# A change to a kernel

A Trainium2 kernel in raw Bass. Each change is traced through the code before it is run; then its result is given, and at the end why.

## The inputs

From the reference program:

~~~python
kernel_name = 'mk_perceiver_d2_seqx_r8_f1fff7'
~~~

The reference program's inputs, by name, type and shape:

~~~text
x: float32 [2, 128, 256]
ctx_2048: float32 [2, 2048, 256]
mask_BxS2_bk0: bool [2, 2048]
L0_attn_A_log: float32 [256, 16]
L0_attn_D: float32 [256]
L0_attn_W_xproj: float32 [288, 256]
L0_ffn_W: float32 [256, 256]
L0_ffn_bias: float32 [256]
L0_ffn_rw1: float32 [64, 256]
L0_ffn_rb1: float32 [64]
L0_ffn_rw2: float32 [32, 64]
L0_ffn_rb2: float32 [32]
L0_ffn_A: float32 [16, 16, 256]
L0_ffn_B: float32 [16, 256, 16]
L0_ffn_gates: float32 [16]
L1_attn_Wq: float32 [256, 2048]
L1_attn_bq: float32 [2048]
L1_attn_Wc: float32 [256, 1]
L1_attn_bc: float32 [1]
L1_attn_Wk: float32 [256, 128]
L1_attn_bk: float32 [128]
L1_attn_Wv: float32 [256, 128]
L1_attn_bv: float32 [128]
L1_attn_Wlk: float32 [256, 2048]
L1_attn_blk: float32 [2048]
L1_attn_Wlv: float32 [256, 2048]
L1_attn_blv: float32 [2048]
L1_attn_qn_w: float32 [128]
L1_attn_kn_w: float32 [128]
L1_attn_sink_k: float32 [16, 128]
L1_attn_sink_v: float32 [16, 128]
L1_attn_Wo: float32 [2048, 256]
L1_attn_bo: float32 [256]
L1_ffn_W1: float32 [8, 256, 512]
L1_ffn_b1: float32 [8, 512]
L1_ffn_W2: float32 [8, 512, 512]
L1_ffn_b2: float32 [8, 512]
L1_ffn_W3: float32 [8, 512, 256]
L1_ffn_b3: float32 [8, 256]
L1_ffn_Wg: float32 [256, 8]
L1_ffn_bg: float32 [8]
~~~

## The kernel

This version passes the check below. Parts that the changes do not touch are left out, as marked.

~~~python
import math
from contextlib import ExitStack
import numpy as np
import concourse.bass as bass
from concourse import mybir
F32 = mybir.dt.float32
F32R = mybir.dt.float32r
BF16 = mybir.dt.bfloat16
U32 = mybir.dt.uint32
U8 = mybir.dt.uint8
ALU = mybir.AluOpType
ACT = mybir.ActivationFunctionType
X_AXIS = mybir.AxisListType.X
P = 128
NB = 2
D = 256
KD = D // P
KEYS = 2048
NCH = KEYS // P
H0, HD0 = 16, 16
HPG = 4
NHG = H0 // HPG
NG = NB * NHG
HALF_K = KEYS // 2
REP = 12
PARTS = 6
QROWS = PARTS * HD0
SROWS = QROWS + 2
VW = 32
MASKED0 = -10000.0
HIDE = -1.0e30
NS = 16
MAX_AT = [0, 0, 1, 2, 3, 4, 4, 5, 6, 7, 8, 8, 9, 10, 11, 12]
SPREAD_AT = [(5, c) for c in range(8, 15)] + [(6, c) for c in (0, 1, *range(4, 11))]
NE0, RANK, HID0 = 16, 16, 64
NH, HD, BLK, NC = 16, 128, 16, 8
SW = P + NC + 1
ROPE = 64
HALF = ROPE // 2
PROJECTIONS = ([(0, j, n) for j in range(2) for n in range(4)] + [(0, 2, 0), (0, 2, 1)]
               + [(1, j, n) for j in range(2) for n in range(4)] + [(0, 2, 2), (0, 2, 3)] + [(1, 2, n) for n in range(4)])
NE, FF = 8, 512
MF = FF // P
W1, W2, W3 = KD * FF, MF * FF, MF * D
RAW = 4
def view(region, start, words, dtype=F32):
    part = region[:, start:start + words]
    return part if dtype == F32 else part.bitcast(dtype)
def perceiver_program(nc, io, out):
    ctx = ExitStack()
    sems = {}
    with ctx:
        def sb(name, shape, dt=F32):
            return ctx.enter_context(nc.sbuf_tensor(name, shape, dt))
        def S(name):
            if name not in sems:
                sems[name] = ctx.enter_context(nc.semaphore(name))
            return sems[name]
        with nc.sbuf_tensor("reg_a", [P, 16384], F32) as reg_a, nc.sbuf_tensor("reg_b", [P, 26112], F32) as reg_b:
            pass
        part_a = sb("part_a", [P, 16384], F32R)
        part_b = sb("part_b", [P, 26112], F32R)
        ctxT = reg_a[:, 0:8192].rearrange("p (b h k) -> p b h k", b=NB, h=KD)
        ctxN = reg_a[:, 8192:16384].rearrange("p (b c d) -> p b c d", b=NB, c=NCH)
        kS = [view(reg_b, 4096 * i, 4096, BF16).rearrange("p (j k) -> p j k", j=HPG) for i in range(3)]
        ctxK = reg_a[:, 0:8192].rearrange("p (b j k) -> p b j k", b=NB, j=HPG)
        part_at = [((reg_b, 12288), (reg_b, 14336), (reg_b, 16384)), ((reg_a, 0), (reg_a, 2048), (reg_b, 18432))]
        ks3 = [[view(r, a, 2048, BF16).rearrange("p (j k) -> p j k", j=HPG) for r, a in ats] for ats in part_at]
        va = [reg_b[:, 20480 + 2048 * i:20480 + 2048 * (i + 1)].rearrange("p (c j w) -> p c j w", c=NCH, j=HPG)
              for i in range(2)]
        pT = [reg_b[:, 24576 + 512 * i:24576 + 512 * (i + 1)] for i in range(3)]
        bc_row = [reg_b[:, a:a + 4096].rearrange("p (n l) -> p n l", n=2 * NS) for a in (12288, 0)]
# ... lines 73 to 77 left out
        p3 = [reg_b[:, 16384 + 2048 * b:16384 + 2048 * (b + 1)] for b in range(NB)]
        p3T = [reg_b[:, 20480 + 2048 * b:20480 + 2048 * (b + 1)].rearrange("p (c q) -> p c q", c=NCH)
               for b in range(NB)]
        roped = reg_b[:, 16384:18432].rearrange("p (h d) -> p h d", h=NH)
# ... lines 82 to 91 left out
        def weights_of(region, at, gap):
            one = region[:, at:at + W1].rearrange("p (k n) -> p k n", k=KD)
            two = region[:, at + gap * W1:at + gap * W1 + W2].rearrange("p (k n) -> p k n", k=MF)
            three = region[:, at + gap * (W1 + W2):at + gap * (W1 + W2) + W3].rearrange("p (k n) -> p k n", k=MF)
            return one, two, three
# ... lines 97 to 144 left out
        rec = [sb(f"rec{b}", [P, H0]) for b in range(NB)]
        o_sb = sb("o_sb", [P, P])
        wx = sb("wx", [P, KD, D + 3 * 2 * NS])
        a_log = sb("a_log", [P, KD, NS])
# ... lines 149 to 202 left out
        ps = ctx.enter_context(nc.psum_tensor("ps", [P, 8, 512], F32))
        score_a = [ps[:, 0:2, :], ps[:, 2:4, :]]
        score_b = [ps[:, 4, :], ps[:, 5, :]]
        def bank(b, i, cols=512):
            return ps[:, 4 * b + i, 0:cols]
        side = ps[:, 6, 256:512]
        def bankb(i):
            return ps[:, i, :].bitcast(BF16)
        block = ctx.enter_context(nc.Block())
        @block.sync
        def _(sp):
            def load(dst, src, name):
                sp.dma_start(dst, src).then_inc(S(name), 16)
# ... lines 216 to 221 left out
            for i in range(3):
                load(kS[i][QROWS:SROWS, :, :], io["ones"].rearrange("r (j k) -> r j k", j=HPG), "ones_in")
            for g in range(NG):
                b, hg = divmod(g, NHG)
                if g >= 3:
                    sp.wait_ge(S("pv_done"), NCH * (g - 2))
                for part, at in enumerate(((0, 3, 5), (1, 4), (2,))):
                    sp.wait_ge(S(f"k{part + 1}_done"), 2 * (b + 1))
                    for t in at:
                        for half in range(2):
                            row = 32 * hg + HD0 * half
                            sp.dma_start(kS[g % 3][HD0 * t:HD0 * (t + 1), :, HALF_K * half:HALF_K * (half + 1)],
                                         ks3[b][part][row:row + HD0, :, :]).then_inc(S(f"kS_in{g % 3}"), 16)
                if g == 0:
                    load(ctxN[:, 0, :, :], io["ctx"][0].rearrange("(c p) d -> p c d", p=P), "ctxN_in0")
# ... lines 237 to 311 left out
        def _(pool):
            def inv_sqrt(t, b):
                pool.wait_ge(S(f"ln_var{b}"), t + 1)
                pool.tensor_tensor(rstd[b][:, :], var_eps[b][:, :], neg_half, ALU.pow).then_inc(S(f"ln_rstd{b}"), 1)
# ... lines 316 to 324 left out
            def state_input(b, h):
                pool.wait_ge(S("dtx_done"), b + 1)
                pool.wait_ge(S("bc_sb"), (8, 20)[b])
                pool.tensor_tensor(state[b][:, h], tmp[b][:, h * P:(h + 1) * P].unsqueeze(1).to_broadcast([P, NS, P]),
                                   bc_row[b][:, 0:NS, :], ALU.mult).then_inc(S("dbx_done"), 1)
            def decay_exponent(h):
                pool.wait_ge(S("ea_done"), 1)
                pool.wait_ge(S("kS_in1"), 16 * REP * 3)
                pool.wait_ge(S("dtx_done"), 1)
                pool.tensor_tensor(decay[0][:, h], dt[0][:, P * h:P * (h + 1)].unsqueeze(1).to_broadcast([P, NS, P]),
                                   ea[:, h, :].unsqueeze(2).to_broadcast([P, NS, P]), ALU.mult)\
                    .then_inc(S("dta_done"), 1)
            for g in range(NG):
                b, hg = divmod(g, NHG)
                if hg == 0:
                    pool.wait_ge(S(f"ctxN_in{b}"), 16)
# ... lines 341 to 359 left out
            def rotated_inv_rms(b, j):
                pool.wait_ge(S("ms_done"), 2 * b + j + 1)
                pool.tensor_tensor(rms[b][:, 16 + 32 * j:32 + 32 * j], rms[b][:, 32 * j:16 + 32 * j],
                                   neg_half.to_broadcast([P, NH]), ALU.pow).then_inc(S("qkrstd_done"), 1)
            def compressed_inv_rms(b):
                pool.wait_ge(S("cms_done"), b + 1)
                pool.tensor_tensor(comp[b][0:NC, 40:41], comp[b][0:NC, 39:40], neg_half[0:NC, :], ALU.pow)\
                    .then_inc(S("crstd_done"), 1)
            def compressed_values(b):
                pool.wait_ge(S("x_done1"), 4)
                pool.wait_ge(S("qkrstd_done"), (2, 4)[b])
                pool.tensor_copy(cvs[32 * b:32 * b + NC, :, :],
                                 ckv[b][:, HD:2 * HD].unsqueeze(1).to_broadcast([NC, NH, HD])).then_inc(S("cvs_done"), 1)
# ... lines 373 to 383 left out
            def round_weights(e, i, name):
                pool.tensor_copy(high[e % 2][i], raw[e % RAW][i]).then_inc(S(name), 1)
# ... lines 386 to 402 left out
        def _(sc):
            steps = [0]
            def link(ins):
                steps[0] += 1
                ins.then_inc(S("act_step"), 1)
                sc.wait_ge(S("act_step"), steps[0])
            def transposed_x(t, b):
                sc.wait_ge(S(f"xT_ps{b}"), t)
                src = side if (t, b) == (1, 0) else bank(b, 0, D)
                sc.copy(xT[b], src.rearrange("p (k q) -> p k q", k=KD)).then_inc(S(f"xT_sb{b}"), 1)
            def key_part1(n):
                b, pair = divmod(n, 2)
                if b == 1:
                    sc.wait_ge(S("k3_done"), 2)
                sc.wait_ge(S(f"ctxK_in{n}"), 16)
                sc.copy(ks3[b][0][:, 2 * pair:2 * pair + 2, :], ctxK[:, b, 2 * pair:2 * pair + 2, :])\
                    .then_inc(S("k1_done"), 1)
            def key_part2(n):
                b, pair = divmod(n, 2)
                sc.wait_ge(S("kres_done"), n + 1)
                sc.copy(ks3[b][1][:, 2 * pair:2 * pair + 2, :], ctxK[:, b, 2 * pair:2 * pair + 2, :])\
                    .then_inc(S("k2_done"), 1)
            key_part1(0)
# ... lines 426 to 428 left out
            for b in range(NB):
                sc.wait_ge(S("qT_ps"), b + 1)
                for i in range(2):
                    sc.copy(qT[b][0:QROWS, 8 * i:8 * i + 8, :],
                            bankb(2 * b + i)[0:QROWS, :].rearrange("p (h q) -> p h q", h=8))\
                        .then_inc(S("qT_sb"), 1)
            def max_rows(g):
                b, hg = divmod(g, NHG)
                sc.wait_ge(S("nmT_ready"), g + 1)
                sc.copy(qT[b][QROWS:SROWS, HPG * hg:HPG * (hg + 1), :],
                        bankb(6)[0:2, 0:HPG * P].rearrange("p (j q) -> p j q", j=HPG)).then_inc(S("nm_rows"), 1)
            key_part1(2)
            key_part1(3)
            def weigh_masked(b):
                sc.wait_ge(S("e_arg"), b + 1)
                sc.activation(e_val[b][:, :], e_arg[b][:, :], ACT.Exp).then_inc(S("e_val"), 1)
            def copy_z(b):
                sc.wait_ge(S("z_ready"), b + 1)
                sc.copy(dt[b][:, :], (side, bank(1, 1, D))[b]).then_inc(S("z_sb"), 1)
            def softplus_exp(b):
                sc.wait_ge(S("z_abs"), b + 1)
                link(sc.activation(tmp[b][:, :], tmp[b][:, :], ACT.Exp, scale=-1.0))
            def softplus_log(b):
                sc.activation(tmp[b][:, :], tmp[b][:, :], ACT.Ln, bias=1.0).then_inc(S("log_done"), 1)
            def bc_copy(b, i):
                sc.wait_ge(S("bc_ps"), 16 * b + i + 1)
                rows = (2, 4)[b]
                src = side if b == 0 else bank(1, 2 + i % 2)
                sc.copy(bc_row[b][:, rows * i:rows * (i + 1), :], src.rearrange("p (n l) -> p n l", n=rows))\
                    .then_inc(S("bc_sb"), 1)
            def decay_exp(b, h):
                sc.wait_ge(S("dta_done"), KD * b + h + 1)
                sc.activation(decay[b][:, h], decay[b][:, h], ACT.Exp, scale=-1.0).then_inc(S("decay_done"), 1)
            def hidden_exp(b):
                sc.wait_ge(S("hid_lin"), b + 1)
                sc.activation(tmp2[b][0:HID0, 0:P], tmp[b][0:HID0, 0:P], ACT.Exp, scale=-1.0)\
                    .then_inc(S("hid_exp"), 1)
            def gap_exp(b):
                sc.wait_ge(S("gap_done"), b + 1)
                sc.activation(small[b][:, 1:2], small[b][:, 0:1], ACT.Exp).then_inc(S("gap_exp"), 1)
            def wxaT(b):
                sc.wait_ge(S("wxaT_ps"), b + 1)
                sc.copy(tmp2[b][:, :], bank(b, 0, D)).then_inc(S("wxaT_sb"), 1)
            def exp3(b):
                sc.wait_ge(S("m3_done"), b + 1)
                sc.activation(p3[b].rearrange("p (i k) -> p i k", i=4), ps[:, 4 * b:4 * b + 4, :], ACT.Exp,
                              bias=m3[b][:, 1:2], scale=1.0 / 16.0, accum_out=m3[b][:, 2:3])\
                    .then_inc(S("p3_done"), 1)
            def p3_columns(b, i):
                sc.wait_ge(S("p3T_ps"), 4 * b + i + 1)
                sc.copy(p3T[b][:, 4 * i:4 * i + 4, :],
                        bank(b, i).rearrange("p (c q) -> p c q", c=4)).then_inc(S("p3T_sb"), 1)
            def state_rates():
                sc.wait_ge(S("ssm_in"), 32)
                sc.activation(ea[:, :, :], a_log[:, :, :], ACT.Exp).then_inc(S("ea_done"), 1)
            beside = {(3, 9): [(state_rates,)], (4, 1): [(weigh_masked, 0)], (4, 10): [(transposed_x, 1, 0)],
                      (4, 12): [(copy_z, 0)], (5, 0): [(softplus_exp, 0)], (5, 1): [(softplus_log, 0)], (6, 2): [(decay_exp, 0, 0)],
                      (6, 6): [(decay_exp, 0, 1)],
                      (7, 11): [(transposed_x, 2, 0)], (7, 13): [(hidden_exp, 0)]}
            for i, (g, c) in enumerate(SPREAD_AT):
                beside.setdefault((g, c + 1), []).append((bc_copy, 0, i))
            max_rows(0)
            for g in range(NG):
                for c in range(NCH):
                    n = NCH * g + c
                    if (g, c) in beside:
                        for step in beside[g, c]:
                            step[0](*step[1:])
                    if g >= 1 and c == 3:
                        sc.wait_ge(S("oT_ready"), g)
                        pb, pg = divmod(g - 1, NHG)
                        sc.copy(o_all[pb][:, pg], ps[:, 6, 0:2 * P].rearrange("p (u j w) -> p u j w", u=2, j=HPG))\
                            .then_inc(S("o_all"), 1)
                    sc.wait_ge(S("score_b"), n + 1)
                    if n >= 3:
                        sc.wait_ge(S("pv_done"), n - 2)
                    sc.activation(pT[n % 3], score_b[n % 2], ACT.Exp).then_inc(S("exp_done"), 1)
                if g + 1 < NG:
                    max_rows(g + 1)
                sc.wait_ge(S("pv_done"), NCH * (g + 1))
                sc.copy(o_sb[:, :], ps[:, 7, 0:P]).then_inc(S("o_sb"), 1)
            sc.wait_ge(S("oT_ready"), NG)
            sc.copy(o_all[1][:, NHG - 1], ps[:, 6, 0:2 * P].rearrange("p (u j w) -> p u j w", u=2, j=HPG))\
                .then_inc(S("o_all"), 1)
            def projected(b, j, quarters=range(4)):
                for n in quarters:
                    sc.wait_ge(S("proj_ps"), PROJECTIONS.index((b, j, n)) + 1)
                    sc.copy((qf, kf, lv)[j][b][:, 4 * n:4 * n + 4, 0:HD],
                            bank(b, n % 2).rearrange("p (h d) -> p h d", h=4)).then_inc(S("proj_sb"), 1)
            def square(b, j):
                sc.wait_ge(S("proj_sb"), PROJECTIONS.index((b, j, 3)) + 1)
                if j == 1:
                    sc.wait_ge(S("q_roped"), b + 1)
                elif b > 0:
                    sc.wait_ge(S("k_roped"), b)
                sc.activation(squares, (qf, kf)[j][b][:, :, 0:HD], ACT.Square).then_inc(S("sq_done"), 1)
            def rotated_columns(b, j):
                for i in range(4):
                    sc.wait_ge(S("qkT_ps"), 8 * b + 4 * j + i + 1)
                    sc.copy((qf, kf)[j][b][:, 4 * i:4 * i + 4, 0:HD],
                            bank(b, 2 + i % 2).rearrange("p (h d) -> p h d", h=4)).then_inc(S("qkT_sb"), 1)
            def block_exp(b):
                sc.wait_ge(S("c_shift"), b + 1)
                sc.activation(ckr[b][0:1, :], ckr[b][0:1, :], ACT.Exp).then_inc(S("c_exp"), 1)
            def block_columns(b):
                sc.wait_ge(S("entT_ps"), b + 1)
                sc.copy(comp[b][:, 0:2 * NC], bank(b, 2, 2 * NC)).then_inc(S("entT_sb"), 1)
            def key_tail(b):
                sc.wait_ge(S("ckT_ps"), b + 1)
                sc.copy(comp[b][:, 16:16 + NC], bank(b, 3, NC)).then_inc(S("ckT_sb"), 1)
                sc.wait_ge(S("ckT_sb"), b + 1)
                sc.copy(kf[b][:, :, HD:HD + NC], comp[b][:, 16:16 + NC].unsqueeze(1).to_broadcast([P, NH, NC]))\
                    .then_inc(S("kT_tail"), 1)
                sc.copy(kf[b][:, :, HD + NC:SW], sinkT.unsqueeze(2)).then_inc(S("kT_tail"), 1)
            def weights(n):
                g, b = divmod(n, NB)
                sc.wait_ge(S("nb_done"), n + 1)
                for j in range(HPG):
                    s = ps[:, 4 * b + j // 2, 256 * (j % 2):256 * (j % 2) + SW]
                    scale = rms[b][:, 16 + HPG * g + j:17 + HPG * g + j]
                    sc.activation(pr[b][:, j, 0:P], s[:, 0:P], ACT.Exp, bias=att[b][:, 8 + j:9 + j],
                                  scale=scale, accum_out=att[b][:, 16 + j:17 + j]).then_inc(S("pr_exp"), 1)
                    sc.activation(pr[b][:, j, P:SW], s[:, P:SW], ACT.Exp, bias=att[b][:, 12 + j:13 + j],
                                  scale=scale, accum_out=att[b][:, 20 + j:21 + j]).then_inc(S("pr_exp"), 1)
# ... lines 553 to 606 left out
            def weight_columns(n):
                b = n % NB
                sc.wait_ge(S("prT_ps"), n + 1)
                sc.copy(prT[b], bank(b, 2).rearrange("p (j q) -> p j q", j=HPG)).then_inc(S("prT_sb"), 1)
                sc.copy(pcT[b][32 * b:32 * b + NC + 1, :, :],
                        bank(b, 3)[0:NC + 1, :].rearrange("p (j q) -> p j q", j=HPG)).then_inc(S("prT_sb"), 1)
            for n in range(NB * NHG):
# ... lines 614 to 622 left out
            def hidden(e, layer):
                for m in range(MF):
                    n = MF * e + m + 1
                    sc.wait_ge(S(f"h{layer + 1}_ps"), n)
                    sc.activation(hid[layer][:, m, :], ps[:, 2 + m, 0:NB * P], ACT.Gelu,
                                  bias=(b1, b2)[layer][:, e, m:m + 1]).then_inc(S(f"h{layer + 1}_sb"), 1)
                    sc.wait_ge(S(f"h{layer + 1}_sb"), n)
                    sc.copy(hid_high[layer][:, m, :], hid[layer][:, m, :]).then_inc(S(f"h{layer + 1}_high"), 1)
            for e in range(NE):
                hidden(e, 0)
                if e + 1 < NE:
                    if e >= 1:
                        sc.wait_ge(S("h2_ps"), MF * e)
                    sc.wait_ge(S(f"expert_in{(e + 1) % RAW}"), 48 * ((e + 1) // RAW + 1))
                    sc.copy(high[(e + 1) % 2][1], raw[(e + 1) % RAW][1]).then_inc(S("w2_high"), 1)
                hidden(e, 1)
                if e == 0:
                    sc.wait_ge(S("combT_ps"), 1)
                    sc.copy(combT, ps[0:NE, 0, 0:NB * P]).then_inc(S("combT_sb"), 1)
        @block.tensor
        def _(pe):
            def x_to_columns(t, b):
                pe.wait_ge(S(f"xn_done{b}"), t + 1)
                dst = side if (t, b) == (1, 0) else bank(b, 0, D)
                for k in range(KD):
                    mm = pe.transpose(dst[:, k * P:(k + 1) * P], xn[b][:, k * P:(k + 1) * P], ident)
                mm.then_inc(S(f"xT_ps{b}"), 1)
            pe.wait_ge(S("const_in"), 32)
            for b in range(NB):
# ... lines 652 to 655 left out
                mm.then_inc(S("qT_ps"), 1)
            def scores_for_max(g, part):
                b, hg = divmod(g, NHG)
                j, quarter = divmod(part, 4)
                m = 8 * g + part // 2
                i = part % 2
                if part == 0:
                    pe.wait_ge(S(f"kS_in{g % 3}"), 16 * REP * (g // 3 + 1))
                    pe.wait_ge(S("qT_sb"), 4)
                if m >= 2 and i == 0:
                    pe.wait_ge(S("max_done"), m - 1)
                q = qT[b][0:QROWS, HPG * hg + j, :]
                k = kS[g % 3][0:QROWS, j, 512 * quarter:512 * (quarter + 1)]
                if quarter < 3:
                    mm = pe.matmul(score_a[m % 2][:, i, :], q, k, start=True, stop=True)
                else:
                    pe.matmul(score_a[m % 2][:, i, 0:384], q, k[:, 0:384], start=True, stop=True)
                    pe.matmul(score_a[m % 2][:, i, 384:512], q, k[:, 384:512], start=True, stop=False)
                    mm = pe.matmul(score_a[m % 2][:, i, 384:512], identb, hide_q, start=False, stop=True)
                if i == 1:
                    mm.then_inc(S("score_a"), 1)
            def max_to_rows(g):
                b, hg = divmod(g, NHG)
                pe.wait_ge(S("nm_done"), g + 1)
                if g >= 2:
                    pe.wait_ge(S("o_all"), g - 1)
                for j in range(HPG):
                    mm = pe.transpose(bankb(6)[0:2, P * j:P * (j + 1)], nm[b][:, HPG * hg + j, :], identb)
                mm.then_inc(S("nmT_ready"), 1)
            def scores_shifted(g, c):
                b, hg = divmod(g, NHG)
                n = NCH * g + c
                if c == 0:
                    pe.wait_ge(S("nm_rows"), g + 1)
                    pe.wait_ge(S("ones_in"), 48)
                if n >= 2:
                    pe.wait_ge(S("exp_done"), n - 1)
                last = c == NCH - 1
                for j in range(HPG):
                    cols = score_b[n % 2][:, P * j:P * (j + 1)]
                    if last:
                        pe.matmul(cols, identb, hide_k, start=True, stop=False)
                    mm = pe.matmul(cols, kS[g % 3][0:SROWS, j, P * c:P * (c + 1)], qT[b][0:SROWS, HPG * hg + j, :],
                                   start=not last, stop=True)
                mm.then_inc(S("score_b"), 1)
            def values(g, c):
                n = NCH * g + c
                if c == 0:
                    pe.wait_ge(S("va_ready"), g + 1)
                    pe.wait_ge(S("ones_set"), 3)
                    if g >= 1:
                        pe.wait_ge(S("o_sb"), g)
                pe.wait_ge(S("exp_done"), n + 1)
                for j in range(HPG):
                    mm = pe.matmul(ps[VW * j:VW * (j + 1), 7, 0:P], va[g % 2][:, c, j, :], pT[n % 3][:, P * j:P * (j + 1)],
                                   start=c == 0, stop=c == NCH - 1)
                mm.then_inc(S("pv_done"), 1)
            def outputs_to_rows(g):
                pe.wait_ge(S("o_sb"), g + 1)
                if g + 1 < NG:
                    pe.wait_ge(S("nm_rows"), g + 2)
                pe.transpose(ps[:, 6, 0:P], o_sb[:, :], ident)
                pe.matmul(ps[:, 6, P:2 * P], later, va[g % 2][:, NCH - 1].rearrange("p j w -> p (j w)"),
                          start=True, stop=True).then_inc(S("oT_ready"), 1)
            def step_sizes(b):
                pe.wait_ge(S("ssm_in"), 32)
                pe.wait_ge(S(f"xT_sb{b}"), 1)
                z = (side, bank(1, 1, D))[b]
                for h in range(KD):
                    for k in range(KD):
                        mm = pe.matmul(z[:, P * h:P * (h + 1)], wx[:, k, P * h:P * (h + 1)], xT[b][:, k, :],
                                       start=k == 0, stop=k == KD - 1)
                mm.then_inc(S("z_ready"), 1)
            def state_maps(b):
                pe.wait_ge(S("z_sb"), b + 1)
                bc = (side[0:96, 0:P], ps[0:96, 5, 256:256 + P])[b]
                for k in range(KD):
                    mm = pe.matmul(bc, wx[:, k, D:D + 3 * 2 * NS], xT[b][:, k, :],
                                   start=k == 0, stop=k == KD - 1)
                mm.then_inc(S("bc_rows"), 1)
            def spread(b, i):
                pe.wait_ge(S("bc_split"), b + 1)
                if b == 0 and i >= 1:
                    pe.wait_ge(S("bc_sb"), i)
                if b == 1 and i >= 2:
                    pe.wait_ge(S("bc_sb"), 16 + i - 1)
                rows = (2, 4)[b]
                dst = side if b == 0 else bank(1, 2 + i % 2)
                for r in range(rows):
                    n = rows * i + r
# ... lines 746 to 748 left out
            def sum_states(b, h):
                pe.wait_ge(S("hc_done"), KD * b + h + 1)
                for n in range(NS):
                    mm = pe.matmul(bank(b, 0)[:, P * h:P * (h + 1)], state[b][:, h, n, :], ident, start=n == 0, stop=n == NS - 1)
                if h == KD - 1:
                    mm.then_inc(S("y_ps"), 1)
            def lora_products(b):
                pe.wait_ge(S("lora_in"), 128)
                pe.wait_ge(S(f"xT_sb{b}"), 2)
                for k in range(KD):
                    mm = pe.matmul(bank(b, 1)[0:HID0, 0:P], rw1[:, k, :], xT[b][:, k, :], start=k == 0, stop=k == KD - 1)
                mm.then_inc(S("hid_ps"), 1)
                for k in range(KD):
                    mm = pe.matmul(bank(b, 2, D), xT[b][:, k, :], w_lora[:, k, D:2 * D], start=k == 0, stop=k == KD - 1)
                mm.then_inc(S("xa_ps"), 1)
            def lora_logits(b):
                pe.wait_ge(S("hid_sb"), b + 1)
                pe.matmul(bank(b, 3)[:, 0:NE0], tmp[b][0:HID0, P:2 * P], rw2[:, :], start=True, stop=True)\
                    .then_inc(S("logit_ps"), 1)
                for k in range(KD):
                    pe.matmul(bank(b, 1, D), xT[b][:, k, :], w_lora[:, k, 0:D], start=k == 0, stop=False)
            def lora_columns(b):
                pe.wait_ge(S("wxa_done"), b + 1)
                for k in range(KD):
                    mm = pe.transpose(bank(b, 0)[:, k * P:(k + 1) * P], tmp[b][:, k * P:(k + 1) * P], ident)
                mm.then_inc(S("wxaT_ps"), 1)
            def lora_up(b):
                pe.wait_ge(S("wxaT_sb"), b + 1)
                for k in range(KD):
                    mm = pe.matmul(bank(b, 1, D), tmp2[b][:, k * P:(k + 1) * P], w_up[:, k, :], start=False,
                                   stop=k == KD - 1)
                mm.then_inc(S("lora_ps"), 1)
            def scores3(b, part):
                if part == 0:
                    pe.wait_ge(S("mask_row"), 2)
                    pe.wait_ge(S(f"xT_sb{b}"), 3)
                    pe.wait_ge(S(f"x_done{b}"), 3)
                    pe.wait_ge(S(f"ctxT_in{b}"), 16)
                for i in range(2 * part, 2 * part + 2):
                    for k in range(KD):
                        pe.matmul(bank(b, i), xT[b][:, k, :], ctxT[:, b, k, 512 * i:512 * (i + 1)],
                                  start=k == 0, stop=False)
                    mm = pe.matmul(bank(b, i), onesb[0:1, :], mask_row[0:1, KEYS * b + 512 * i:KEYS * b + 512 * (i + 1)],
                                   start=False, stop=True)
                if part == 1:
                    mm.then_inc(S("s3_ps"), 1)
            def p3_to_columns(b):
                pe.wait_ge(S("p3_done"), b + 1)
                for i in range(4):
                    for c in range(4):
                        mm = pe.transpose(bank(b, i)[:, P * c:P * (c + 1)],
                                          p3[b][:, P * (4 * i + c):P * (4 * i + c + 1)], ident)
                    mm.then_inc(S("p3T_ps"), 1)
            def outputs3(b):
                for c in range(NCH):
                    if c % 4 == 0:
                        pe.wait_ge(S("p3T_sb"), 4 * b + c // 4 + 1)
                    mm = pe.matmul(bank(b, 0, D), p3T[b][:, c, :], ctxN[:, b, c, :], start=c == 0, stop=c == NCH - 1)
                mm.then_inc(S("o3_ps"), 1)
            def misc_read(name, count):
                pe.wait_ge(S(name), count)
            beside = {(4, 9): [(misc_read, "o_all", 4), (x_to_columns, 1, 0)], (4, 11): [(step_sizes, 0)],
                      (5, 4): [(misc_read, "o_all", 5), (state_maps, 0)], (6, 4): [(misc_read, "o_all", 6)],
                      (7, 0): [(sum_states, 0, 0)], (7, 4): [(sum_states, 0, 1)], (7, 9): [(x_to_columns, 2, 0)],
                      (7, 11): [(lora_products, 0)], (7, 15): [(lora_logits, 0)]}
            for i, at in enumerate(SPREAD_AT):
                beside.setdefault(at, []).append((spread, 0, i))
            read_before_rows = {5: ("z_sb", 1), 6: ("bc_sb", 7), 7: ("bc_sb", 16)}
            read_before_outputs = {5: ("bc_sb", 9)}
            for part in range(16):
                scores_for_max(0, part)
            max_to_rows(0)
            for g in range(NG):
                for c in range(NCH):
                    scores_shifted(g, c)
                    if c == NCH - 1 and g + 1 < NG:
                        if g + 1 in read_before_rows:
                            misc_read(*read_before_rows[g + 1])
                        max_to_rows(g + 1)
                    if c > 0:
                        values(g, c - 1)
                    if c == 2 and g >= 1:
                        if g - 1 in read_before_outputs:
                            misc_read(*read_before_outputs[g - 1])
                        outputs_to_rows(g - 1)
                    if g + 1 < NG:
                        for part in range(16):
                            if MAX_AT[part] == c:
                                scores_for_max(g + 1, part)
                    if (g, c) in beside:
                        for step in beside[g, c]:
                            step[0](*step[1:])
                values(g, NCH - 1)
            outputs_to_rows(NG - 1)
            def projection(b, j, quarters=range(4)):
                pe.wait_ge(S(f"xT_sb{b}"), 4)
                pe.wait_ge(S(f"wqkv_in{j}"), 64)
                for n in quarters:
                    at = PROJECTIONS.index((b, j, n))
                    before = [i for i in range(at) if PROJECTIONS[i][0] == b and PROJECTIONS[i][2] % 2 == n % 2]
                    if before:
                        pe.wait_ge(S("proj_sb"), before[-1] + 1)
                    pe.matmul(bank(b, n % 2), onesb[32 * j:32 * j + 3, :], bias3[32 * j:32 * j + 3, 512 * n:512 * (n + 1)],
                              start=True, stop=False)
                    for i in range(KD):
                        mm = pe.matmul(bank(b, n % 2), xT[b][:, i, :], w_qkv[:, j, i, 512 * n:512 * (n + 1)],
                                       start=False, stop=i == KD - 1)
                    mm.then_inc(S("proj_ps"), 1)
            def rotated_to_columns(b, j):
                pe.wait_ge(S(("q_roped", "k_roped")[j]), b + 1)
                for i in range(4):
                    if i >= 2 or j == 1:
                        pe.wait_ge(S("qkT_sb"), 8 * b + 4 * j + i - 1)
                    for c in range(4):
                        mm = pe.transpose(bank(b, 2 + i % 2)[:, P * c:P * (c + 1)], roped[:, 4 * i + c, :], ident)
                    mm.then_inc(S("qkT_ps"), 1)
            def block_scores(b):
                pe.wait_ge(S("tab_in"), 224)
                pe.wait_ge(S(f"xT_sb{b}"), 4)
                for k in range(KD):
                    mm = pe.matmul(bank(b, 2)[0:1, 0:P], w_c[:, k:k + 1], xT[b][:, k, :], start=k == 0, stop=k == KD - 1)
                mm.then_inc(S("c_ps"), 1)
            def block_column(b):
                pe.wait_ge(S("c_soft"), b + 1)
                pe.matmul(bank(b, 3)[:, 0:1], ckr[b][0:1, :], ident[0:1, 0:1], start=True, stop=True)\
                    .then_inc(S("ccol_ps"), 1)
            def block_entries(b):
                pe.wait_ge(S("in_blk"), b + 1)
                for k in range(KD):
                    mm = pe.matmul(bank(b, 2)[:, NC * k:NC * (k + 1)], xn[b][:, P * k:P * (k + 1)],
                                   comp[b][:, 24:24 + NC], start=True, stop=True)
                mm.then_inc(S("entT_ps"), 1)
            def compressed(b):
                pe.wait_ge(S("entT_sb"), b + 1)
                for k in range(KD):
                    mm = pe.matmul(bank(b, 3)[0:NC, 0:2 * HD], comp[b][:, NC * k:NC * (k + 1)], wkv[:, k, :],
                                   start=k == 0, stop=k == KD - 1)
                mm.then_inc(S("ckv_ps"), 1)
            def compressed_key_columns(b):
                pe.wait_ge(S("ck_roped"), b + 1)
                pe.wait_ge(S("qkT_sb"), (8, 12)[b])
                pe.transpose(bank(b, 3)[:, 0:NC], ckr[b][:, :], ident[0:NC, 0:NC]).then_inc(S("ckT_ps"), 1)
            def scores4(n):
                g, b = divmod(n, NB)
                if g >= 1:
                    pe.wait_ge(S("pr_exp"), 8 * (n - NB + 1))
                for j in range(HPG):
                    h = HPG * g + j
                    s = ps[:, 4 * b + j // 2, 256 * (j % 2):256 * (j % 2) + SW]
                    pe.matmul(s, qf[b][:, h, :], kf[b][:, h, :], start=True, stop=False)
                    mm = pe.matmul(s, identb, hide_s, start=False, stop=True)
                mm.then_inc(S("s4_ps"), 1)
# ... lines 901 to 961 left out
            def weights_to_columns(n):
                g, b = divmod(n, NB)
                pe.wait_ge(S("pr_norm"), 2 * (n + 1))
                if g >= 1:
                    pe.wait_ge(S("mT_sb"), n - NB + 1)
                for j in range(HPG):
                    pe.transpose(bank(b, 2)[:, P * j:P * (j + 1)], pr[b][:, j, 0:P], ident)
                for j in range(HPG):
                    mm = pe.transpose(bank(b, 3)[0:NC + 1, P * j:P * (j + 1)], pr[b][:, j, P:SW], ident)
                mm.then_inc(S("prT_ps"), 1)
            def mix_values(n):
                g, b = divmod(n, NB)
                pe.wait_ge(S("prT_sb"), 2 * (n + 1))
                for j in range(HPG):
                    h = HPG * g + j
                    pe.matmul(bank(b, 3)[:, P * j:P * (j + 1)], lv[b][:, h, :], prT[b][:, j, :], start=True, stop=False)
                    mm = pe.matmul(bank(b, 3)[:, P * j:P * (j + 1)], cvs[32 * b:32 * b + NC + 1, h, :],
                                   pcT[b][32 * b:32 * b + NC + 1, j, :], start=False, stop=True)
                mm.then_inc(S("mT_ps"), 1)
            def attention_out(b, heads):
                for h in heads:
                    if h == 0:
                        pe.wait_ge(S("wo_in"), 16)
                        pe.wait_ge(S("pr_exp"), 8 * (NB * (NHG - 1) + b + 1))
                    if h % HPG == 0:
                        pe.wait_ge(S("mT_sb"), NB * (h // HPG) + b + 1)
                    mm = pe.matmul(bank(b, 0, D), qf[b][:, h, :], w_o[:, h, :], start=h == 0, stop=h == NH - 1)
                if h == NH - 1:
                    mm.then_inc(S("o4_ps"), 1)
            for n in range(NB * NHG):
                if n + 2 < NB * NHG:
                    scores4(n + 2)
                else:
                    attention_out(n % NB, range(0, NH - 2 * HPG))
                weights_to_columns(n)
# ... lines 997 to 1011 left out
            def products(out, terms, lower_done=None, done=0):
                terms = list(terms)
                for i, (left, right) in enumerate(terms):
                    if lower_done:
                        pe.wait_ge(S(lower_done), done + i + 1)
                    for u, v in ((0, 0), (1, 0), (0, 1)):
                        mm = pe.matmul(out, left[u], right[v], start=(i, u, v) == (0, 0, 0),
                                       stop=(i, u, v) == (len(terms) - 1, 0, 1))
                return mm
            def hidden1(e):
                w = high[e % 2][0], low[e % 2][0]
                pe.wait_ge(S("w_low"), 3 * e + 1)
                for m in range(MF):
                    if e >= 1:
                        pe.wait_ge(S("h2_sb"), MF * (e - 1) + m + 1)
                    elif m == MF - 1:
                        pe.wait_ge(S("g_shift"), NB)
                    products(ps[:, 2 + m, 0:NB * P],
                             (([part[:, k, P * m:P * (m + 1)] for part in w], (x_high[:, k, :], x_low[:, k, :]))
                              for k in range(KD))).then_inc(S("h1_ps"), 1)
            def hidden2(e):
                w = high[e % 2][1], low[e % 2][1]
                h = hid_high[0], hid_low[0]
                pe.wait_ge(S("w_low"), 3 * e + 2)
                for m in range(MF):
                    pe.wait_ge(S("h1_sb"), MF * e + m + 1)
                    products(ps[:, 2 + m, 0:NB * P],
                             (([part[:, k, P * m:P * (m + 1)] for part in w], [part[:, k, :] for part in h])
                              for k in range(MF)), "h1_low", MF * e).then_inc(S("h2_ps"), 1)
            def expert_out(e):
                w = high[e % 2][2], low[e % 2][2]
                h = hid_high[1], hid_low[1]
                pe.wait_ge(S("w_low"), 3 * e + 3)
                for b in range(NB):
                    if e >= 1:
                        pe.wait_ge(S("eo_added"), NB * (e - 1) + b + 1)
                    products(ps[:, 6 + b, 0:D],
                             (([part[:, k, P * b:P * (b + 1)] for part in h], [part[:, k, :] for part in w])
                              for k in range(MF)), "h2_low", MF * e).then_inc(S("eo_ps"), 1)
# ... lines 1051 to 1069 left out
        def _(ve):
            steps = [0]
            def link(ins):
                steps[0] += 1
                ins.then_inc(S("dve_step"), 1)
                ve.wait_ge(S("dve_step"), steps[0])
            def ln_stats(t, b):
                if t > 0:
                    ve.wait_ge(S(f"x_done{b}"), t)
                link(ve.bn_stats(stats[b][:, :], x[b][:, :]))
                link(ve.bn_aggr(mean_var[b][:, :], stats[b][:, :]))
                ve.tensor_scalar(var_eps[b][:, :], mean_var[b][:, 1:2], 1e-5, None, ALU.add)\
                    .then_inc(S(f"ln_var{b}"), 1)
            def ln_apply(t, b):
                ve.wait_ge(S(f"ln_rstd{b}"), t + 1)
                ve.tensor_scalar(xn[b][:, :], x[b][:, :], mean_var[b][:, 0:1], rstd[b][:, :],
                                 ALU.subtract, ALU.mult).then_inc(S(f"xn_done{b}"), 1)
            def layer_norm(t):
                for b in range(NB):
                    ln_stats(t, b)
                for b in range(NB):
                    ln_apply(t, b)
            ve.wait_ge(S("x_in"), 32)
            layer_norm(0)
            def key_residue(n):
                b, pair = divmod(n, 2)
                ve.wait_ge(S("k1_done"), n + 1)
                keys = ctxK[:, b, 2 * pair:2 * pair + 2, :]
                ve.tensor_tensor(keys, keys, ks3[b][0][:, 2 * pair:2 * pair + 2, :], ALU.subtract)\
                    .then_inc(S("kres_done"), 1)
            def key_part3(n):
                b, pair = divmod(n, 2)
                ve.wait_ge(S("k2_done"), n + 1)
                ve.wait_ge(S("kres_done"), n + 1)
                ve.tensor_tensor(ks3[b][2][:, 2 * pair:2 * pair + 2, :], ctxK[:, b, 2 * pair:2 * pair + 2, :],
                                 ks3[b][1][:, 2 * pair:2 * pair + 2, :], ALU.subtract).then_inc(S("k3_done"), 1)
            def key_part2(n):
                b, pair = divmod(n, 2)
                ve.wait_ge(S("kres_done"), n + 1)
                ve.tensor_copy(ks3[b][1][:, 2 * pair:2 * pair + 2, :], ctxK[:, b, 2 * pair:2 * pair + 2, :])\
                    .then_inc(S("k2_done"), 1)
            def split_queries(b):
                ve.wait_ge(S(f"xn_done{b}"), 1)
                q = tmp[b][:, :].rearrange("p (h d) -> p h d", h=H0)
                r = tmp2[b][:, :].rearrange("p (h d) -> p h d", h=H0)
                link(ve.tensor_scalar(tmp[b][:, :], xn[b][:, :], 1.0 / math.sqrt(HD0), None, ALU.mult))
                link(ve.tensor_copy(q_split[b][:, :, 0:3, :], q.unsqueeze(2).to_broadcast([P, H0, 3, HD0])))
                link(ve.tensor_tensor(r, q, q_split[b][:, :, 0, :], ALU.subtract))
                link(ve.tensor_copy(q_split[b][:, :, 3:5, :], r.unsqueeze(2).to_broadcast([P, H0, 2, HD0])))
                ve.tensor_tensor(q_split[b][:, :, 5, :], r, q_split[b][:, :, 3, :], ALU.subtract)\
                    .then_inc(S("q_split"), 1)
            def masked_weight(b):
                link(ve.tensor_tensor(e_arg[b][:, :], nm[b][:, :, 0], nm[b][:, :, 1], ALU.add))
                ve.tensor_scalar(e_arg[b][:, :], e_arg[b][:, :], MASKED0, 80.0, ALU.add, ALU.min)\
                    .then_inc(S("e_arg"), 1)
# ... lines 1125 to 1136 left out
            def step_magnitude(b):
                ve.wait_ge(S("z_sb"), b + 1)
                ve.scalar_tensor_tensor(tmp[b][:, :], dt[b][:, :], -1.0, dt[b][:, :], ALU.mult, ALU.max)\
                    .then_inc(S("z_abs"), 1)
            def step_and_input(b):
                ve.wait_ge(S("log_done"), b + 1)
                link(ve.scalar_tensor_tensor(dt[b][:, :], dt[b][:, :], 0.0, tmp[b][:, :], ALU.max, ALU.add))
                ve.wait_ge(S(f"xT_sb{b}"), 1)
                ve.tensor_tensor(tmp[b][:, :].rearrange("p (k l) -> p k l", k=KD),
                                 dt[b][:, :].rearrange("p (k l) -> p k l", k=KD), xT[b], ALU.mult)\
                    .then_inc(S("dtx_done"), 1)
# ... lines 1148 to 1160 left out
            def decay_exponent(b, h):
                ve.wait_ge(S("ea_done"), 1)
                ve.wait_ge(S("dtx_done"), b + 1)
                ve.tensor_tensor(decay[b][:, h], dt[b][:, P * h:P * (h + 1)].unsqueeze(1).to_broadcast([P, NS, P]),
                                 ea[:, h, :].unsqueeze(2).to_broadcast([P, NS, P]), ALU.mult)\
                    .then_inc(S("dta_done"), 1)
            def scan(b, h):
                ve.wait_ge(S("decay_done"), KD * b + h + 1)
                link(ve.memset(decay[b][:, h, :, 0:1], 0.0))
                ve.wait_ge(S("dbx_done"), KD * b + h + 1)
                link(ve.tensor_tensor_scan(state[b][:, h].rearrange("p n l -> p (n l)"),
                                           decay[b][:, h].rearrange("p n l -> p (n l)"),
                                           state[b][:, h].rearrange("p n l -> p (n l)"), 0.0, ALU.mult, ALU.add))
            def read_states(b, h):
                ve.wait_ge(S("bc_sb"), (16, 24)[b])
                ve.tensor_tensor(state[b][:, h], state[b][:, h], bc_row[b][:, NS:2 * NS, :], ALU.mult)\
                    .then_inc(S("hc_done"), 1)
            def add_states(b):
                ve.wait_ge(S("lora_in"), 128)
                ve.wait_ge(S("dta_done"), KD * (b + 1))
                link(ve.tensor_tensor(tmp2[b][:, :], xn[b][:, :], d_row, ALU.mult))
                link(ve.tensor_tensor(x[b][:, :], x[b][:, :], tmp2[b][:, :], ALU.add))
                ve.wait_ge(S("y_ps"), b + 1)
                ve.tensor_tensor(x[b][:, :], bank(b, 0, D), x[b][:, :], ALU.add)\
                    .then_inc(S(f"x_done{b}"), 1)
# ... lines 1186 to 1196 left out
            def lora_top(b):
                ve.wait_ge(S("logit_ps"), b + 1)
                link(ve.tensor_tensor(logit[b][:, :], bank(b, 3, NE0), rb2[:, :], ALU.add))
                link(ve.tensor_tensor(logit[b][:, :], logit[b][:, :], gates[:, :], ALU.add))
                link(ve.max(top8[b][:, :], logit[b][:, :]))
                ve.tensor_tensor(small[b][:, 0:1], top8[b][:, 1:2], top8[b][:, 0:1], ALU.subtract)\
                    .then_inc(S("gap_done"), 1)
                link(ve.max_index(idx8[b][:, :], top8[b][:, :], logit[b][:, :]))
                link(ve.tensor_copy(idxf[b][:, :], idx8[b][:, :]))
# ... lines 1206 to 1218 left out
            def lora_add(b):
                ve.wait_ge(S("mask_in"), 32)
                link(ve.tensor_tensor(x[b][:, :], x[b][:, :], bias0, ALU.add))
                ve.wait_ge(S("lora_ps"), b + 1)
                ve.tensor_tensor(x[b][:, :], bank(b, 1, D), x[b][:, :], ALU.add).then_inc(S(f"x_done{b}"), 1)
            def key_mask():
                ve.wait_ge(S("mask_in"), 32)
                ve.tensor_scalar(mask_row[0:1, :], mask8.bitcast(U8), 16.0e30, -16.0e30, ALU.mult, ALU.add)\
                    .then_inc(S("mask_row"), 2)
            def max3(b):
                ve.wait_ge(S("s3_ps"), b + 1)
                link(ve.reduce_max(m3[b][:, 0:1], ps[:, 4 * b:4 * b + 4, :].rearrange("p i k -> p (i k)"), X_AXIS))
                ve.tensor_scalar(m3[b][:, 1:2], m3[b][:, 0:1], -1.0 / 16.0, None, ALU.mult).then_inc(S("m3_done"), 1)
            def add3(b):
                ve.wait_ge(S("p3_done"), b + 1)
                link(ve.reciprocal(m3[b][:, 3:4], m3[b][:, 2:3]))
                link(ve.tensor_scalar(m3[b][:, 3:4], m3[b][:, 0:1], -8.0e30, m3[b][:, 3:4], ALU.is_gt, ALU.mult))
                ve.wait_ge(S("o3_ps"), b + 1)
                ve.scalar_tensor_tensor(x[b][:, :], bank(b, 0, D), m3[b][:, 3:4], x[b][:, :], ALU.mult, ALU.add)\
                    .then_inc(S(f"x_done{b}"), 1)
# ... lines 1239 to 1250 left out
            def block_scores(b):
                ve.wait_ge(S("c_ps"), b + 1)
                row = ckr[b][0:1, :]
                row3 = row.rearrange("p (c r) -> p c r", c=NC)
                mxb = comp[b][0:1, 120:128]
                link(ve.tensor_scalar(row, bank(b, 2)[0:1, 0:P], b_c, None, ALU.add))
                link(ve.reduce_max(mxb, row3, X_AXIS))
                ve.tensor_tensor(row3, row3, mxb.unsqueeze(2).to_broadcast([1, NC, BLK]), ALU.subtract)\
                    .then_inc(S("c_shift"), 1)
            def block_softmax(b):
                row3 = ckr[b][0:1, :].rearrange("p (c r) -> p c r", c=NC)
                mxb = comp[b][0:1, 120:128]
                ve.wait_ge(S("c_exp"), b + 1)
                link(ve.reduce_sum(mxb, row3, X_AXIS))
                link(ve.reciprocal(mxb, mxb))
                ve.tensor_tensor(row3, row3, mxb.unsqueeze(2).to_broadcast([1, NC, BLK]), ALU.mult)\
                    .then_inc(S("c_soft"), 1)
            def block_map(b):
                ve.wait_ge(S("ccol_ps"), b + 1)
                ve.tensor_scalar(comp[b][:, 24:24 + NC], in_block, bank(b, 3)[:, 0:1], None, ALU.mult)\
                    .then_inc(S("in_blk"), 1)
# ... lines 1272 to 1317 left out
            def rope_q(b):
                rope(b, 0, qf[b], "q", "q_roped")
                link(ve.tensor_scalar(rms[b][:, 16:32], rms[b][:, 16:32], 1.0 / math.sqrt(HD), None, ALU.mult))
            def rope_k(b, meanwhile):
                rope(b, 1, kf[b][:, :, 0:HD], "k", "k_roped", meanwhile)
# ... lines 1323 to 1428 left out
            def mixed(n):
                g, b = divmod(n, NB)
                ve.wait_ge(S("mT_ps"), n + 1)
                ve.tensor_copy(qf[b][:, HPG * g:HPG * (g + 1), :],
                               bank(b, 3).rearrange("p (j q) -> p j q", j=HPG)).then_inc(S("mT_sb"), 1)
            def lower_weights(e, i):
                ve.wait_ge(S(("w13_high", "w2_high", "w13_high")[i]), (2 * e + 1, e + 1, 2 * e + 2)[i])
                ve.tensor_tensor(low[e % 2][i], raw[e % RAW][i], high[e % 2][i], ALU.subtract).then_inc(S("w_low"), 1)
# ... lines 1437 to 1480 left out
            def lower_hidden(e, layer):
                for m in range(MF):
                    ve.wait_ge(S(f"h{layer + 1}_high"), MF * e + m + 1)
                    ve.tensor_tensor(hid_low[layer][:, m, :], hid[layer][:, m, :], hid_high[layer][:, m, :],
                                     ALU.subtract).then_inc(S(f"h{layer + 1}_low"), 1)
            def add_expert(e):
                for b in range(NB):
                    ve.wait_ge(S("eo_ps"), NB * e + b + 1)
                    if e >= 1:
                        ve.wait_ge(S("eo_added"), NB * (e - 1) + b + 1)
                    ve.scalar_tensor_tensor(x[b][:, :], ps[:, 6 + b, 0:D], comb[b][:, e:e + 1], x[b][:, :],
                                            ALU.mult, ALU.add).then_inc(S("eo_added"), 1)
# ... lines 1493 to 1539 left out
def kernel(**inputs):
# ... lines 1541 to 1543 left out
    T = np.transpose
# ... lines 1545 to 1567 left out
    io = {n[3:]: nc.dram_tensor(n, v.shape, mybir.dt.from_np(v.dtype), kind="ExternalInput").ap()
          for n, v in arrays.items()}
    out = nc.dram_tensor("out", (NB, P, D), F32, kind="ExternalOutput").ap()
# ... lines 1571 to 1573 left out
~~~

## The check

Each version is built for the chip and then run in the instruction-level simulator with its race detector on. The run must end, and the outputs must be finite and agree with the reference within bounds. A version can fail by a data race, a semaphore race, a deadlock, NaN or inf, wrong values, a read of memory that it has not written, or a refusal by the build. The simulator fills memory that was never written with NaN and refuses most reads of bytes that still belong to an earlier tile. The race detector takes semaphore waits and drains, with what follows from them, as order. Queue order serves between TensorE's matmuls and transposes, except in the row-tile case below; on another engine it does not order a compute instruction's write after an earlier compute instruction's read, whatever the distance. It also counts as data races, when nothing orders them, two engines on one PSUM bank and 32-partition quadrant, reads included; two matmuls from different row tiles of one tiling mode into one bank and quadrant; and two Pool instructions in which different Q7 cores both read or both write the same 16 partitions, the cores being counted from each operand's start partition. A wait on an engine's compute instruction covers its earlier compute instructions. Most reads of SBUF or PSUM bytes last written under another tensor's name are refused, padding included.

## Change 1, to the kernel above

~~~diff
--- before.py
+++ after.py
@@ -30,7 +30,8 @@
 MASKED0 = -10000.0
 HIDE = -1.0e30
 NS = 16
-MAX_AT = [0, 0, 1, 2, 3, 4, 4, 5, 6, 7, 8, 8, 9, 10, 11, 12]
+MAX_AT = [(-1, 2), (0, 2), (1, 3), (2, 2), (3, 2), (4, 3), (5, 2)]
+FIRST_AT = [(3, 4), (4, 4), (5, 4), (6, 4)]
 SPREAD_AT = [(5, c) for c in range(8, 15)] + [(6, c) for c in (0, 1, *range(4, 11))]
 NE0, RANK, HID0 = 16, 16, 64
 NH, HD, BLK, NC = 16, 128, 16, 8
@@ -487,6 +488,9 @@
                       (7, 11): [(transposed_x, 2, 0)], (7, 13): [(hidden_exp, 0)]}
             for i, (g, c) in enumerate(SPREAD_AT):
                 beside.setdefault((g, c + 1), []).append((bc_copy, 0, i))
+            def unnormalised(g):
+                sc.wait_ge(S("pv_done"), NCH * (g + 1))
+                sc.copy(o_sb[:, :], ps[:, 7, 0:P]).then_inc(S("o_sb"), 1)
             max_rows(0)
             for g in range(NG):
                 for c in range(NCH):
@@ -494,19 +498,20 @@
                     if (g, c) in beside:
                         for step in beside[g, c]:
                             step[0](*step[1:])
-                    if g >= 1 and c == 3:
+                    if g >= 1 and c == 2:
+                        unnormalised(g - 1)
+                    if g >= 1 and c == 5:
                         sc.wait_ge(S("oT_ready"), g)
                         pb, pg = divmod(g - 1, NHG)
                         sc.copy(o_all[pb][:, pg], ps[:, 6, 0:2 * P].rearrange("p (u j w) -> p u j w", u=2, j=HPG))\
                             .then_inc(S("o_all"), 1)
+                    if c == NCH - 1 and g + 1 < NG:
+                        max_rows(g + 1)
                     sc.wait_ge(S("score_b"), n + 1)
                     if n >= 3:
                         sc.wait_ge(S("pv_done"), n - 2)
                     sc.activation(pT[n % 3], score_b[n % 2], ACT.Exp).then_inc(S("exp_done"), 1)
-                if g + 1 < NG:
-                    max_rows(g + 1)
-                sc.wait_ge(S("pv_done"), NCH * (g + 1))
-                sc.copy(o_sb[:, :], ps[:, 7, 0:P]).then_inc(S("o_sb"), 1)
+            unnormalised(NG - 1)
             sc.wait_ge(S("oT_ready"), NG)
             sc.copy(o_all[1][:, NHG - 1], ps[:, 6, 0:2 * P].rearrange("p (u j w) -> p u j w", u=2, j=HPG))\
                 .then_inc(S("o_all"), 1)
@@ -815,30 +820,44 @@
                 beside.setdefault(at, []).append((spread, 0, i))
             read_before_rows = {5: ("z_sb", 1), 6: ("bc_sb", 7), 7: ("bc_sb", 16)}
             read_before_outputs = {5: ("bc_sb", 9)}
+            parts_at = {}
+            for nxt in range(1, NG):
+                part = 0
+                for pair, count in FIRST_AT if nxt == 1 else MAX_AT:
+                    g, k = divmod(8 * (nxt - 1) + pair, 8)
+                    parts_at.setdefault((g, k), []).extend((nxt, part + i) for i in range(count))
+                    part += count
+            def side_work(g, c):
+                for step in beside.get((g, c), ()):
+                    step[0](*step[1:])
             for part in range(16):
                 scores_for_max(0, part)
             max_to_rows(0)
             for g in range(NG):
-                for c in range(NCH):
+                for k in range(NCH // 2):
+                    c = 2 * k
                     scores_shifted(g, c)
-                    if c == NCH - 1 and g + 1 < NG:
+                    side_work(g, c)
+                    scores_shifted(g, c + 1)
+                    if k == NCH // 2 - 1 and g + 1 < NG:
                         if g + 1 in read_before_rows:
                             misc_read(*read_before_rows[g + 1])
                         max_to_rows(g + 1)
-                    if c > 0:
+                    if k > 0:
+                        values(g, c - 2)
                         values(g, c - 1)
-                    if c == 2 and g >= 1:
+                    elif g > 0:
+                        values(g - 1, NCH - 2)
+                        values(g - 1, NCH - 1)
+                    if k == 1 and g >= 1:
                         if g - 1 in read_before_outputs:
                             misc_read(*read_before_outputs[g - 1])
                         outputs_to_rows(g - 1)
-                    if g + 1 < NG:
-                        for part in range(16):
-                            if MAX_AT[part] == c:
-                                scores_for_max(g + 1, part)
-                    if (g, c) in beside:
-                        for step in beside[g, c]:
-                            step[0](*step[1:])
-                values(g, NCH - 1)
+                    for nxt, part in parts_at.get((g, k), ()):
+                        scores_for_max(nxt, part)
+                    side_work(g, c + 1)
+            values(NG - 1, NCH - 2)
+            values(NG - 1, NCH - 1)
             outputs_to_rows(NG - 1)
             def projection(b, j, quarters=range(4)):
                 pe.wait_ge(S(f"xT_sb{b}"), 4)
~~~

### Trace

1. Hunks in order.
 - Constants: `MAX_AT` becomes seven (pair, count) entries, and `FIRST_AT` is new. These set when `scores_for_max` fills banks 0-3.
 - ACT: `unnormalised(g)` reads bank 7 into `o_sb` and increments `o_sb`. It moves to (g+1, c=2).
 - ACT: the `o_all` copy from bank 6 moves from c == 3 to c == 5. `max_rows(g+1)` moves before the exponential of c = 15.
 - PE: `parts_at` and `side_work` are new. The chunk loop runs in pairs k = 0..7 with c = 2k. `values` lags by a pair and crosses into the next group. `outputs_to_rows(g-1)` is issued at k == 1.

2. Part counts. `MAX_AT` sums 2+2+3+2+2+3+2 = 16, and `FIRST_AT` sums 4·4 = 16. For nxt = 1 the parts land at (0,3)..(0,6). For nxt = 2 they start at `divmod(8 - 1, 8)` = (0,7) and end at (1,5). For nxt = 7 they end at (6,5), ahead of `max_to_rows(7)` at (6,7). Every group gets parts 0..15, in order.

3. Does the paired score/value order lock? `scores_shifted` waits `exp_done` at n-1, and ACT waits `pv_done` at n-2.
 - First trip, g = 0, k = 0: scores 0 and 1 need nothing from the exponentials.
 - k = 1: score 2 needs exponential 0 and score 3 needs exponential 1. Neither waits on a value product. Values 0 and 1 follow.
 - Middle, c = 8: score 9 needs exponential 7, which needs value 4. Value 4 was issued at c = 6.
 - At (g,0): score (g,1) needs exponential (g-1,15), which needs value (g-1,12), issued at (g-1, k=7).
 - Last: values 14 and 15 of group 7 follow the loop, before `outputs_to_rows(7)`.
 The core recurrence moves.

4. Bank 7 and `o_sb`. `values(g, 0)` at k = 1 waits `pe.wait_ge(S("o_sb"), g)`. ACT supplies it at (g,2), after `pv_done` reaches 16g from `values(g-1,15)` at (g,0). To reach (g,2), ACT needs exponential (g,1), whose `pv_done` need of 16g-1 is met at (g,0). `o_sb` is not overwritten before the product reads it, because ACT waits `oT_ready` at g at (g,5), ahead of the next `unnormalised`. Both directions are ordered.

5. Does `max_rows(g+1)` ahead of the c = 15 exponential lock? It needs `nmT_ready`, from `max_to_rows(g+1)` after score 15. Score 15 needs exponential 13, already issued on ACT. `max_to_rows` needs `o_all` at g, supplied at (g,5). The Vector side of the maxima is left out, so nothing is claimed about its placement. In the printed lines the order holds.

6. The key buffers. `scores_for_max(g, 0)` at (g-2, 7) waits `kS_in{g % 3}` at 16·12·(g//3+1). The sync queue starts those loads once `pv_done` is 16(g-2), reached at PE (g-2,0). The last readers of the old keys, scores of group g-3, precede that `pv_done` on the PE.

7. The side work relies on `o_all`, and `o_all` now comes two chunks later. Each `misc_read` needs a check.
 - (4,9) waits `o_all` 4, supplied at ACT (4,5). `side_work(4,9)` runs at the end of k = 4, after scores 8 and 9, so ACT can pass chunk 5.
 - (5,4) waits `o_all` 5. This runs mid-trip at k = 2, after score (5,4) and before score (5,5). ACT reaches (5,5) once exponential (5,4) is issued, and that score is out. ACT `beside` has no entry at (5,5), and `oT_ready` 5 came from k = 1. It passes.
 - (6,4) waits `o_all` 6, supplied at ACT (6,5). Here ACT may have other work at (6,5).

8. What does ACT do at (6,5)? `SPREAD_AT` has indices 0..6 at (5,8)..(5,14), 7 at (6,0), 8 at (6,1) and 9 at (6,4). `beside.setdefault((g, c + 1), []).append((bc_copy, 0, i))` therefore places `bc_copy(0, 9)` at (6,5). In the ACT loop the `if (g, c) in beside` block comes before `if g >= 1 and c == 5`. So `bc_copy(0, 9)` executes first, and waits `S("bc_ps")` at 16·0 + 9 + 1 = 10.

9. Who brings `bc_ps` to 10? `spread(0, 9)` on the PE at (6,4). The PE's list there is `[(misc_read, "o_all", 6)]` with the spread appended, so `pe.wait_ge(S("o_all"), 6)` comes first. The increment inside `spread` is left out, but `bc_copy`'s count of i+1 matches one per spread. Spreads 0..8 have then brought `bc_ps` to 9.

10. Who brings `o_all` to 6? Only the ACT copy at g = 6, c == 5; the five earlier copies give 5, and the one after the loop comes later still. It sits behind `bc_copy(0, 9)` in ACT program order. The PE waits for `o_all` 6, held by ACT; ACT waits for `bc_ps` 10, held by the PE. In the earlier kernel the copy sat at c == 3, ahead of (6,5), so no cycle existed. Timing cannot break it, since each wait precedes the needed increment in its own stream.

11. Is an earlier stop or race visible?
 - `max_to_rows(6)` waits `bc_sb` 7, from ACT (5,15), where `beside` precedes `max_rows`. This closes.
 - `outputs_to_rows(5)` waits `bc_sb` 9, from `bc_copy(0, 8)` at (6,2), after `decay_exp(0, 0)`. That one needs `dta_done`, whose Pool wait on `kS_in1` at 576 depends on `pv_done` 80, met at (5,0).
 - Bank 6 at (6,0): `spread(0, 7)` follows `scores_shifted(6, 0)`, which waited `nm_rows` 7, so ACT's row read has ended.
 The printed lines show no race before (6,4).

12. Weighing: the recurrence, bank 7 and keys are ordered. The cycle at PE (6,4) against ACT (6,5) is certain on every schedule that reaches it. The expected result is a stop in group 6, with the PE on `o_all` 6 and ACT on `bc_ps` 10. The left-out Vector lines are the remaining uncertainty, and they increment neither semaphore in any printed line.

Verdict before the run: it deadlocks (chance of passing: 3 in 100).

### Result

The version deadlocked.

~~~text
DeadlockException: Deadlock detected!
simulate(): machine quiescent with 12 timeline(s) still parked — deadlock:
  Core 0: ACT waits for PE, PE waits for ACT.
  Core 0: ACT is stuck at I-805 (TensorCopy, kernel.py:458): bc_ps (Sem182) is 9 and must be >= 10. PE I-2937 (Matmult, kernel.py:751) would add 1, but comes 2 instructions after I-2935, where PE is stuck; 14 more instructions would add to it.
  Core 0: PE is stuck at I-2935 (EventSemaphore, just before kernel.py:751): o_all (Sem172) is 5 and must be >= 6. ACT I-807 (TensorCopy, kernel.py:506) would add 1, but comes 1 instruction after I-805, where ACT is stuck; 2 more instructions would add to it.
  Core 0: SP is stuck at I-206 (DMACopy, kernel.py:216): hc_done (Sem120) is 0 and must be >= 2. DVE I-5446 (TensorTensor, kernel.py:1195) would add 1, but comes 8 instructions after I-5432, where DVE is stuck; 3 more instructions wou
~~~

## Trying a fix

Steps 8 to 10 found it: ACT I-805 holds `bc_ps` at 9 of 10, PE I-2935 holds `o_all` at 5 of 6. The repair must put the c == 5 `o_all` copy ahead of `beside`; no other printed ACT entry falls at chunk 5.

~~~diff
--- before.py
+++ after.py
@@ -496,4 +496,9 @@
                 for c in range(NCH):
                     n = NCH * g + c
+                    if g >= 1 and c == 5:
+                        sc.wait_ge(S("oT_ready"), g)
+                        pb, pg = divmod(g - 1, NHG)
+                        sc.copy(o_all[pb][:, pg], ps[:, 6, 0:2 * P].rearrange("p (u j w) -> p u j w", u=2, j=HPG))\
+                            .then_inc(S("o_all"), 1)
                     if (g, c) in beside:
                         for step in beside[g, c]:
@@ -501,9 +506,4 @@
                     if g >= 1 and c == 2:
                         unnormalised(g - 1)
-                    if g >= 1 and c == 5:
-                        sc.wait_ge(S("oT_ready"), g)
-                        pb, pg = divmod(g - 1, NHG)
-                        sc.copy(o_all[pb][:, pg], ps[:, 6, 0:2 * P].rearrange("p (u j w) -> p u j w", u=2, j=HPG))\
-                            .then_inc(S("o_all"), 1)
                     if c == NCH - 1 and g + 1 < NG:
                         max_rows(g + 1)
~~~

At (6,5) ACT needs only exponential (6,4) and `oT_ready` 6, both supplied before PE side work (6,4). The copy then raises `o_all` to 6, and `spread(0, 9)` raises `bc_ps` to 10. Bank 6 stays ordered, since that spread still waits for the copy. The later spreads find their `bc_sb` counts. The remaining risk is a second fault in group 7 or in the left-out Vector order, which the deadlock hid; a pass is likelier. Chance of passing: 83 in 100.

The patched version passed the check.

The pass confirms that the order inside the trip was the fault; the stop hid no second one that this check finds. The left-out Vector lines, which the forecast named as a risk, raised nothing. The patch cures the fault, adds no wait and keeps the whole change; it was not run on a chip. By the code, moving the copy to `c == 4` would also break the cycle, untested, so the copy need not stand ahead of `beside`, as the forecast said it must.

## Why change 1 failed

The rule, from the code and the message: two engines deadlock when each waits for an increment queued behind the other's own wait. Before the change the copy stood at `c == 3`, ahead of every spread of group 6 that waits for it. A chip would hang too: the waits are in the program, and the Trainium skill's page on debugging hangs names an unsatisfiable set of semaphore waits as a usual cause.

The trace in hindsight. The verdict before the run was right, and steps 8 to 10 decided it. Step 9 inferred one `bc_ps` increment per spread, since that line is left out; the message bears this out. Step 5 left the placement of the Vector maxima open; the stop in group 6 shows that earlier groups got through, and the patched version's pass covers the rest. Step 11's claim of no race in the printed lines before (6, 4) agrees with both runs.

To carry over. When an instruction that signals another engine is moved later in its engine's order, list the waits that it now comes after, in its new trip and in the trips that it passed. Then check whether the signals they await sit behind a wait for that instruction, on the other engine or through a chain of engines.
